# A change to a kernel

A Trainium2 kernel in raw Bass. Each change is traced through the code before it is run; then its result is given, and at the end why.

## The inputs

From the reference program:

~~~python
kernel_name = 'mk_xattn_seq_d2_seqx_r8_e5b3ff'
~~~

The reference program's inputs, by name, type and shape:

~~~text
x: float32 [8, 56, 256]
ctx_2048: float32 [8, 1500, 256]
mask_BxS2_bf1: bool [8, 1500]
L0_xattn_ln1_scale: float32 [256]
L0_xattn_ln1_offset: float32 [256]
L0_xattn_wq1: float32 [256, 2048]
L0_xattn_bq1: float32 [2048]
L0_xattn_wk1: float32 [256, 2048]
L0_xattn_bk1: float32 [2048]
L0_xattn_wv1: float32 [256, 2048]
L0_xattn_bv1: float32 [2048]
L0_xattn_wo1: float32 [2048, 256]
L0_xattn_bo1: float32 [256]
L0_xattn_bias_k1: float32 [1, 1, 16, 128]
L0_xattn_bias_v1: float32 [1, 1, 16, 128]
L0_xattn_ln2_scale: float32 [256]
L0_xattn_ln2_offset: float32 [256]
L0_xattn_wq2: float32 [256, 2048]
L0_xattn_bq2: float32 [2048]
L0_xattn_wk2: float32 [256, 2048]
L0_xattn_bk2: float32 [2048]
L0_xattn_wv2: float32 [256, 2048]
L0_xattn_bv2: float32 [2048]
L0_xattn_wo2: float32 [2048, 256]
L0_xattn_bo2: float32 [256]
L0_xattn_bias_k2: float32 [1, 1, 16, 128]
L0_xattn_bias_v2: float32 [1, 1, 16, 128]
L0_xattn_ln_mlp_scale: float32 [256]
L0_xattn_ln_mlp_offset: float32 [256]
L0_xattn_w_fc1: float32 [256, 1024]
L0_xattn_b_fc1: float32 [1024]
L0_xattn_w_fc2: float32 [1024, 256]
L0_xattn_b_fc2: float32 [256]
L1_xattn_Wq: float32 [256, 256]
L1_xattn_Wk: float32 [256, 256]
L1_xattn_Wv: float32 [256, 256]
L1_xattn_Wo: float32 [256, 256]
L1_xattn_ln_gamma: float32 [256]
L1_xattn_ln_beta: float32 [256]
L1_xattn_gate: float32 [1]
~~~

## The kernel

This version passes the check below. Parts that the changes do not touch are left out, as marked.

~~~python
from contextlib import ExitStack
import concourse.bass as bass
from concourse import mybir
ALU = mybir.AluOpType
ACT = mybir.ActivationFunctionType
F32 = mybir.dt.float32
F16 = mybir.dt.float16
BF16 = mybir.dt.bfloat16
U8 = mybir.dt.uint8
AX_X = mybir.AxisListType.X
B, Q, D, T, H, F = 8, 56, 256, 1500, 16, 1024
P = 128
DC = D // P
NQ = B * Q
R = H * Q
RT = R // P
# ... lines 17 to 19 left out
TILES = B * RT
# ... lines 21 to 24 left out
HPC = 4
WCH = H // HPC
L = 3
KD = 128
KA = D // H
HW = 4
NW = H // HW
WR = HW * Q
WC = HW * KA
W_SCALE = 64.0
# ... lines 35 to 41 left out
VSLOTS = 33
KSLOTS = 6
UNIT = 2 * D
EPS = 1e-5
QK_SCALE = KD ** -0.5 / W_SCALE ** 2
PROB_SCALE = 4096.0
UP = 2.0 ** 14
# ... lines 49 to 60 stand in the diff
    for _n in ("bq", "bk", "bv", "bias_k"):
# ... lines 62 to 68 left out
def build(nc, x_t, ctx_nat, ctx_t, ctx_p, mask, pack, vrows, gate, wq, wk, wv, wo, wkv2, wq2, wo2, w1, w2, scratch, out):
    es = ExitStack()
    with es:
        def sb(name, shape, dt=F32):
            return es.enter_context(nc.sbuf_tensor(name, shape, dt))
        def sem(name):
            return es.enter_context(nc.semaphore(name))
# ... lines 76 to 82 left out
        core = sb("core", [P, (VSLOTS + KSLOTS) * UNIT // 2 + probT_bytes // 4])
# ... lines 84 to 86 left out
        at = 2 * NT * UNIT // 2
# ... lines 88 to 103 left out
        bkd = core[:, at:at + 2 * H].rearrange("p (l h) -> p l h", l=2)
# ... lines 105 to 113 stand in the diff
        nmax = core[:, at:at + 2].rearrange("p (i n) -> p i n", i=2)
        at += 2
        assert at <= (VSLOTS + KSLOTS) * UNIT // 2
        probT = arena.bitcast(F16).rearrange("p (x r) -> p x r", x=2 * NT)
        prob = sb("prob", [P, 2, T + 4])
        WSL = DC * HPC * P
        at = 4 * WSL
# ... lines 121 to 123 left out
        at = 4 * WSL
# ... lines 125 to 128 left out
        av = arena[:, at:at + 2 * D].bitcast(F16).rearrange("p (i n) -> p i n", i=2)
# ... lines 130 to 135 stand in the diff
        xT = sb("xT", [P, DC, NQ])
        pk = sb("pk", [P, NPACK])
# ... lines 138 to 154 left out
        rstd = sb("rstd", [P, B * NT])
        mask8 = sb("mask8", [P, T], U8)
# ... lines 157 to 164 stand in the diff
        at += NT * UNIT
        aph = flat[:, at:at + 2 * TC].bitcast(F16).rearrange("p (i n) -> p i n", i=2)
# ... lines 167 to 169 left out
        wqa = spare[:, 2 * DC * UNIT:4 * DC * UNIT].bitcast(F32).rearrange("p (c w e) -> p c w e", c=DC, w=NW)
        woa = spare[:, 4 * DC * UNIT:6 * DC * UNIT].bitcast(F32).rearrange("p (w e) -> p w e", w=NW)
# ... lines 172 to 181 stand in the diff
        M = SC[:, 5 * 512:6 * 512]
        PV = [es.enter_context(nc.psum_tensor(f"PV{i}", [P, 512], F32)) for i in range(2)]
# ... lines 184 to 187 left out
        wo_half = sem("wo_half")
        var_half = sem("var_half")
        var_sum = sem("var_sum")
        f2_half = sem("f2_half")
# ... lines 192 to 197 stand in the diff
        kv_lo = sem("kv_lo")
# ... lines 199 to 202 left out
        as_max = sem("as_max")
# ... lines 204 to 207 left out
        aph_lo = sem("aph_lo")
        apth_full = [sem(f"apth_full{k}") for k in range(2)]
        aptl_full = [sem(f"aptl_full{k}") for k in range(2)]
        apv_done = sem("apv_done")
# ... lines 212 to 221 stand in the diff
        stage_free = sem("stage_free")
        mask_full = sem("mask_full")
        mask_ready = sem("mask_ready")
        const_ready = sem("const_ready")
# ... lines 226 to 236 left out
        x_ready = sem("x_ready")
        q_mm = sem("q_mm")
        qp_mm = sem("qp_mm")
# ... lines 240 to 247 left out
        m_lo = sem("m_lo")
        w_hi = sem("w_hi")
        w_lo = sem("w_lo")
        in_qo = sem("in_qo")
        aq_mm = sem("aq_mm")
# ... lines 253 to 259 stand in the diff
        max_part = sem("max_part")
# ... lines 261 to 290 left out
        wo_mm = sem("wo_mm")
        f1_mm = sem("f1_mm")
        f2_mm = sem("f2_mm")
        tg_ready = sem("tg_ready")
        out_done = sem("out_done")
        rs_row = sem("rs_row")
        q_hi = sem("q_hi")
        q_lo = sem("q_lo")
# ... lines 299 to 304 left out
        x_biased = sem("x_biased")
# ... lines 306 to 310 left out
        W_Q, W_O = [], []
# ... lines 312 to 321 left out
        def split_of(i):
            n = i // 2
            w = chunks[n][0].shape[1] // 2
            part = slice(i % 2 * w, (i % 2 + 1) * w)
# ... lines 326 to 332 stand in the diff
        SLOT_UNITS = [(4, 5), (6,), (7, 8), (9, 10), (11,), (NT, NT + 1), (NT + 2, NT + 3)]
        SLOT_KEYS = {0: 0, 2: 1, 4: 2, 5: 3}
        SLOT_WINDOWS = {1: (-1, 2), 2: (-1, 3), 4: (0, 0), 6: (0, 1)}
        SLOT_PICKS = {0: (-1, 1), 2: (-1, 2), 3: (-1, 3), 5: (0, 0)}
# ... lines 337 to 339 left out
        def at_slot(table, y):
            b, s = divmod(y, RT)
            if s not in table:
                return None
            back, w = table[s]
            return (b + back, w) if 0 <= b + back < B else None
        def unit_bank(n, y):
            if n < PRE_UNITS:
                return (M, S[1])[n % 2]
            return (TB + [M])[n % NB]
# ... lines 350 to 358 stand in the diff
        def scores_of(y):
            return SC[:, 0:T]
        def col(name, c):
            a = PACK[name] + c
            return pk[:, a:a + 1]
        SETS = ((S[0], S[1], S[2]), (TB[0], TB[1], M))
# ... lines 365 to 374 left out
        def _(sp):
# ... lines 376 to 508 left out
            for y in range(RT * B + 1):
# ... lines 510 to 515 left out
                    piece(2, b + 2, s, False)
# ... lines 517 to 525 stand in the diff
            def link(ins):
                steps[0] += 1
                ins.then_inc(pool_step, 1)
                pool.wait_ge(pool_step, steps[0])
            nc.gpsimd.memset(dmean[:, :], 1.0 / D).then_inc(mean_const, 1)
# ... lines 531 to 536 left out
            for r in TOK_ROWS:
                link(nc.gpsimd.affine_select(out=onehot[:, :], in_=onehot[:, :], compare_op=ALU.not_equal, fill=1.0, base=-r,
                                             pattern=[[-1, H]], channel_multiplier=1))
            link(nc.gpsimd.memset(ident[:, :], 0.0))
            nc.gpsimd.affine_select(out=ident[:, :], in_=ident[:, :], compare_op=ALU.not_equal, fill=1.0, base=0,
                                    pattern=[[-1, P]], channel_multiplier=1).then_inc(const_ready, 1)
            pool.wait_ge(bkd_ready, 1)
            for l in range(2):
                for i in range(2):
                    src = bkd16[:, l, i, :].unsqueeze(2).broadcast_to([P, H, H])
# ... lines 547 to 552 stand in the diff
                if g >= 2:
                    if natural:
                        pool.wait_ge(pv_done, RT * (g - 1))
                    else:
# ... lines 557 to 562 stand in the diff
                    else:
                        w = T * DC // PIECES
                        src = stageT[:, k, :]
# ... lines 566 to 599 stand in the diff
                    pool.wait_ge(ah_mm, H * l)
# ... lines 601 to 621 left out
        def _(pe):
            def mm(o, a, c, start, stop, skip=False):
                return nc.tensor.matmul(o, a, c, start=start, stop=stop, skip_group_check=skip)
            def layer_norm(n, fill):
                if n == 0:
                    pe.wait_ge(in_x, 16)
                for c in range(DC):
                    if n > 0:
                        pe.wait_ge(x_ready, DC * (n - 1) + c + 1)
                    ins = mm(S[2][:, 0:NQ], dmean[:, :], xT[:, c, :], c == 0, c == DC - 1)
# ... lines 632 to 638 stand in the diff
                        ins = mm(VAR[c][0:QP, j:j + 1], sq[:, c, j * QP:(j + 1) * QP], dmean[:, 0:1], True, True)
                    ins.then_inc(var_ready, 1)
                fill(1)
                if n == 0:
                    pe.wait_ge(const_ready, 1)
                pe.wait_ge(rs_ready, n + 1)
                for j in range(NQ // QP):
                    ins = mm(rs[:, j * QP:(j + 1) * QP], std[0:QP, 4 + j:5 + j].broadcast_to([QP, P]),
                             ident[0:QP, 0:QP], True, True)
                ins.then_inc(rs_row, 1)
                fill(2)
            def keep_clock(count):
                for _ in range(count):
                    mm(TB[1][:, 0:P], dmean[:, :], dmean[:, :], True, True)
# ... lines 653 to 671 left out
            def query_projection(l):
                def query(h):
# ... lines 674 to 678 left out
                    if l > 0 or h >= 2:
                        pe.wait_ge(q_lo, H * l + h - 1)
# ... lines 681 to 685 left out
                    ins.then_inc(q_mm, 1)
# ... lines 687 to 696 stand in the diff
                            pe.wait_ge(qp_lo, n - 3)
                        ins = mm3(key_bank(h, c)[:, 0:NQ], lambda i: w[:, i, h % HPC, c * P:(c + 1) * P], q, True, True)
                        ins.then_inc(qp_mm, 1)
                def token_score(h):
                    if l == 0 and h == 0:
                        pe.wait_ge(const_ready, 4)
                    for i in range(2):
                        ins = mm(M[0:2 * H, 0:NQ], bkm[:, l, h, :, :].rearrange("p i g -> p (i g)"), hring[:, h % 4, i, :],
                                 h == 0 and i == 0, h == H - 1 and i == 1)
                    if h == H - 1:
                        ins.then_inc(tok_scores, 1)
                query(0)
                query(1)
                for h in range(H):
                    if h + 2 < H:
                        query(h + 2)
# ... lines 713 to 718 stand in the diff
                b, s = divmod(x, RT)
# ... lines 720 to 761 left out
            def attention(l):
                for x in range(1, TILES + LAG):
                    if x < TILES:
                        scores(l, x)
# ... lines 766 to 771 stand in the diff
                        weigh(l, x - LAG)
            def unit(n, y):
                b, j = divmod(n, NT)
                k = j // JP
                if j % JP == 0:
                    pe.wait_ge(stage_free, 16 * B + PIECES * b + k + 1)
                if n == 0:
                    pe.wait_ge(kv_lo, DC)
                if n < PRE_UNITS and n >= 2:
                    pe.wait_ge(m_lo, n - 1)
                if n == PRE_UNITS:
                    pe.wait_ge(m_lo, PRE_UNITS)
                    pe.wait_ge(aq_lo, NW)
                if n >= PRE_UNITS + NB:
                    pe.wait_ge(m_lo, n - 2)
                i = 0
                for d in range(DC):
                    for ai, wi in PASSES:
                        ins = mm(unit_bank(n, y), ctxA[:, ai, k, d, j % JP * P:(j % JP + 1) * P], wkv[:, wi, d, :],
                                 i == 0, i == 3 * DC - 1)
                        i += 1
                ins.then_inc(m_mm, 1)
# ... lines 794 to 814 left out
            def audio_average(b, w):
# ... lines 816 to 822 stand in the diff
# ... lines 823 to 828 left out
                ins.then_inc(apv_done, 1)
            def audio_attention():
                for y in range(RT * B + 3):
                    if y < RT * B:
                        audio_scores(y)
                    for n in slot_units(y)[0:1]:
                        unit(n, y)
                    if at_slot(SLOT_WINDOWS, y):
# ... lines 837 to 842 stand in the diff
# ... lines 843 to 853 left out
            def output_projection(l):
# ... lines 855 to 873 left out
                for h in range(H):
# ... lines 875 to 879 left out
                    if l == 1 and h == 0:
# ... lines 881 to 883 left out
                        for c in range(DC):
# ... lines 885 to 906 stand in the diff
# ... lines 907 to 910 left out
                    if f == 0:
                        first_product(TB[0][:, 0:NQ], 2, W_M, P).then_inc(f1_mm, 1)
# ... lines 913 to 929 left out
                for f in range(FC):
# ... lines 931 to 933 left out
# ... lines 934 to 951 stand in the diff
            banks = PV + TB
            for w in range(NW):
                for c in range(DC):
                    pe.wait_ge(x_ready, 2 * DC + c + 1)
# ... lines 956 to 965 stand in the diff
        def _(act):
            def table(f):
                nc.scalar.activation(warm[:, :], epsc[:, 0:1], f)
            def layer_norm(n, fill=lambda at: None):
                if n == 0:
                    act.wait_ge(const_ready, 1)
                table(ACT.Sqrt)
                for c in range(DC):
                    act.wait_ge(xc_ready, DC * n + c + 1)
                    nc.scalar.activation(sq[:, c, :], xc[:, c, :], ACT.Square).then_inc(sq_ready, 1)
                fill(0)
                act.wait_ge(var_sum, n + 1)
                nc.scalar.activation(std[0:QP, 8:12], std[0:QP, 0:4], ACT.Sqrt, bias=epsc[0:QP, 0:1])\
                    .then_inc(std_ready, 1)
                fill(1)
                for c in range(DC):
                    act.wait_ge(xn_ready, DC * n + c + 1)
                    nc.scalar.activation(hT[:, 0, c, :], xc[:, c, :], ACT.Identity,
                                         bias=col(f"ln_offset{n}", c)).then_inc(h_hi, 1)
                fill(2)
            def weights_high(i):
# ... lines 987 to 991 left out
                nc.scalar.activation(hi, raw, ACT.Copy, scale=W_SCALE).then_inc(w_hi, 1)
            def query_projection(l):
                for h in range(H + 1):
# ... lines 995 to 1006 stand in the diff
                    if h > 0:
                        for c in range(DC):
                            n = DC * (H * l + h - 1) + c
                            act.wait_ge(qp_mm, n + 1)
                            o = qs16[:, :, 0, c, (h - 1) * Q:h * Q]
                            nc.scalar.activation(o, key_bank(h - 1, c)[:, 0:NQ].rearrange("p (b q) -> p b q", b=B),
                                                 ACT.Copy, scale=QK_SCALE).then_inc(qp_hi, 1)
# ... lines 1014 to 1057 left out
            def unit_high(n, y):
                g = n // JP
                act.wait_ge(m_mm, n + 1)
                if n % JP == 0 and g >= 2:
                    act.wait_ge(kt_full[g % 2], 16 * (g // 2))
                if n >= VSLOTS:
                    act.wait_ge(apv_done, NW * ((n - VSLOTS) // NT + 1))
                nc.scalar.activation(unit_out(n, 0), unit_in(unit_bank(n, y)), ACT.Copy, scale=rstd[:, n:n + 1])\
                    .then_inc(m_hi, 1)
            def audio_exponentiate(y):
                i = y % 2
                act.wait_ge(as_max, y + 1)
                nc.scalar.activation(prob[:, i, 0:T], prob[:, i, 0:T], ACT.Exp, scale=-1.0, bias=mx3[:, i, 0:1],
                                     accum_out=sum3[:, i, 0:1]).then_inc(as_exp, 1)
            def audio_high(y):
                i = y % 2
                act.wait_ge(as_scale, y + 1)
# ... lines 1075 to 1080 stand in the diff
                    .then_inc(mask_sum, 1)
            def mask_addend(b, par):
                act.wait_ge(mask_term, 4 * b + 4)
# ... lines 1084 to 1095 stand in the diff
                        unit_high(n, y)
# ... lines 1097 to 1100 left out
            def output_projection(l):
                act.wait_ge(tok_in, 48 * (l + 1))
                nc.scalar.activation(ptok16, ptok, ACT.Copy, scale=TOK_SCALE).then_inc(ptok_hi, 1)
                for h in range(H):
# ... lines 1105 to 1107 left out
                    nc.scalar.activation(hring[:, h % 4, 0, :], head_bank(h)[:, 0:NQ], ACT.Identity,
                                         bias=col(("bv", l), h)).then_inc(ah_hi, 1)
# ... lines 1110 to 1113 left out
                    if l == 1 and h == 4:
                        for c in range(DC):
                            act.wait_ge(kv_centred, c + 1)
# ... lines 1117 to 1123 stand in the diff
            layer_norm(0, lambda at: [weights_high(2 * W_Q[0] + i) for i in ((0, 1), (2, 3), ())[at]])
# ... lines 1125 to 1128 left out
            layer_norm(1)
# ... lines 1130 to 1141 stand in the diff
            for f in range(FC):
# ... lines 1143 to 1145 left out
                nc.scalar.activation(hid[:, f % 2, :], TB[f % 2][:, 0:NQ], ACT.Gelu, scale=1.0 / W_SCALE,
                                     bias=col("b_fc1", f)).then_inc(f1_act, 1)
# ... lines 1148 to 1166 left out
        def _(dve):
            def layer_norm(n, fill=lambda at: None):
                dve.wait_ge(mean_ready, n + 1)
                for c in range(DC):
                    ins = nc.vector.tensor_tensor(xc[:, c, :], xT[:, c, :], S[2][:, 0:NQ], ALU.subtract)
                    ins.then_inc(xc_ready, 1)
                fill(0)
                dve.wait_ge(var_ready, DC * n + 1)
                nc.vector.tensor_copy(std[0:QP, 0:4], VAR[0][0:QP, 0:4]).then_inc(var_half, 1)
                dve.wait_ge(var_ready, DC * n + DC)
                dve.wait_ge(var_half, n + 1)
                nc.vector.tensor_tensor(std[0:QP, 0:4], VAR[1][0:QP, 0:4], std[0:QP, 0:4], ALU.add).then_inc(var_sum, 1)
                dve.wait_ge(std_ready, n + 1)
                nc.vector.reciprocal(std[0:QP, 4:8], std[0:QP, 8:12]).then_inc(rs_ready, 1)
                fill(1)
                dve.wait_ge(rs_row, n + 1)
                for c in range(DC):
                    nc.vector.scalar_tensor_tensor(xc[:, c, :], xc[:, c, :], col(f"ln_scale{n}", c), rs,
                                                   ALU.mult, ALU.mult).then_inc(xn_ready, 1)
                for c in range(DC):
                    dve.wait_ge(h_hi, DC * n + c + 1)
                    nc.vector.scalar_tensor_tensor(hT[:, 1, c, :], xc[:, c, :], col(f"ln_offset{n}", c),
                                                   hT[:, 0, c, :], ALU.add, ALU.subtract).then_inc(h_ready, 1)
                fill(2)
            def weights_low(i):
                dve.wait_ge(w_hi, i + 1)
                raw, hi, lo = split_of(i)
                nc.vector.scalar_tensor_tensor(lo, raw, W_SCALE, hi, ALU.mult, ALU.subtract).then_inc(w_lo, 1)
            def head_low(h, bank, ready, n, bias, done):
                dve.wait_ge(ready, n)
                nc.vector.scalar_tensor_tensor(hring[:, h % 4, 1, :], bank[:, 0:NQ], bias, hring[:, h % 4, 0, :],
                                               ALU.add, ALU.subtract).then_inc(done, 1)
            def query_projection(l):
                for h in range(H + 1):
                    if h < H:
# ... lines 1202 to 1208 stand in the diff
                    if h > 0:
# ... lines 1210 to 1238 left out
            def output_projection(l):
# ... lines 1240 to 1243 left out
                for h in range(H):
# ... lines 1245 to 1250 left out
                    if l == 1 and h == 0:
                        dve.wait_ge(in_kv, 16)
# ... lines 1253 to 1258 stand in the diff
                            nc.vector.tensor_tensor(kvg[:, c, :], kvg[:, c, :], TB[0], ALU.subtract).then_inc(kv_centred, 1)
                    if l == 1 and h == 5:
                        for c in range(DC):
                            dve.wait_ge(kv_hi, c + 1)
                            nc.vector.scalar_tensor_tensor(wkv[:, 1, c, :], kvg[:, c, :], W_SCALE, wkv[:, 0, c, :],
                                                           ALU.mult, ALU.subtract).then_inc(kv_lo, 1)
# ... lines 1265 to 1307 left out
            def probs_low(t):
# ... lines 1309 to 1312 left out
                nc.vector.scalar_tensor_tensor(ph[:, i, TC:TC + T], prob[:, i, 0:T], UP, ph[:, i, 0:T],
                                               ALU.mult, ALU.subtract).then_inc(ph_lo, 1)
            def unit_low(n, y):
                dve.wait_ge(m_hi, n + 1)
                hi, lo, src = unit_out(n, 0), unit_out(n, 1), unit_in(unit_bank(n, y))
                for i in range(2):
# ... lines 1319 to 1332 stand in the diff
                    ins = nc.vector.bn_stats(stats[:, b, k * JP + j, :], stageN[:, k, j, :])
                ins.then_inc(stats_done, 1)
            def mask_term_of(b):
                dve.wait_ge(mask_sum, b + 1)
                base = 4 * b
# ... lines 1338 to 1345 left out
                dve.wait_ge(mask_term, base + 3)
                nc.vector.tensor_copy(anym[:, 3:4], anym[:, 1:2]).then_inc(mask_term, 1)
            def attention(l):
                for x in range(TILES + LAG + 1):
                    b, s = divmod(x, RT)
# ... lines 1351 to 1357 stand in the diff
                    if 1 <= x <= TILES:
# ... lines 1359 to 1369 stand in the diff
                        bias_stream(f"bo{l}")
                    if x > LAG:
# ... lines 1372 to 1382 stand in the diff
                            dve.wait_ge(mask_ready, b + 1)
# ... lines 1384 to 1425 stand in the diff
                ins = nc.vector.tensor_tensor(bkd[:, l, :], pk[:, a:a + H], pk[:, c:c + H], ALU.subtract)
# ... lines 1427 to 1452 left out
            query_projection(1)
# ... lines 1454 to 1463 stand in the diff
                dve.wait_ge(f1_act, f + 1)
# ... lines 1465 to 1496 left out
            for w in range(NW):
                dve.wait_ge(aq_hi, w + 1)
                nc.vector.scalar_tensor_tensor(qhl[:, w, 1, :], banks[w][:, 0:NQ], -KA ** -0.5, qhl[:, w, 0, :],
                                               ALU.mult, ALU.subtract).then_inc(aq_lo, 1)
                dve.wait_ge(aq_lo, w + 1)
                for h in range(HW):
                    c0 = OFF[w] + (HW * w + h) * Q - BASE[w]
# ... lines 1504 to 1510 stand in the diff
    import numpy as np
# ... lines 1512 to 1526 left out
    def by_rows(w):
        return w.reshape(DC, P, -1).transpose(1, 0, 2).reshape(P, -1)
    def in_rows(v):
        rows = np.zeros((P,) + v.shape[1:], v.dtype)
# ... lines 1531 to 1534 left out
    arrays = {
# ... lines 1536 to 1544 left out
                                   for l in ("1", "2")], axis=1)),
# ... lines 1546 to 1553 stand in the diff
        "w1": a[_L0 + "w_fc1"].reshape(DC, P, 2, F // 2).transpose(2, 1, 0, 3).reshape(2, P, -1),
# ... lines 1555 to 1565 left out
    args.update(wkv2=args.pop("aw_kv"), wq2=args.pop("aw_q"), wo2=args.pop("aw_o"))
# ... lines 1567 to 1570 left out
~~~

## The check

Each version is built for the chip and then run in the instruction-level simulator with its race detector on. The run must end, and the outputs must be finite and agree with the reference within bounds. A version can fail by a data race, a semaphore race, a deadlock, NaN or inf, wrong values, a read of memory that it has not written, or a refusal by the build. The simulator fills memory that was never written with NaN and refuses most reads of bytes that still belong to an earlier tile.

## Change 1, to the kernel above

~~~diff
--- before.py
+++ after.py
@@ -49,12 +49,15 @@
 LAG = 2
 MASKED = 1e30
 FC = F // P
+EARLY = (B - 1) * Q
 WINDOWS = [sorted({r // WR for r in (s * P, s * P + P - 1)}) for s in range(RT)]
 BASE = [w * WR // P * P for w in range(NW)]
 SPAN = [-(-(w + 1) * WR // P) * P - BASE[w] for w in range(NW)]
 OFF = [sum(SPAN[:w]) for w in range(NW + 1)]
 FIRST_TILE = [(w + 1) * WR // P - (1 if (w + 1) * WR % P == 0 else 0) for w in range(NW)]
 LAST_WINDOW = [ws[-1] for ws in WINDOWS]
+STEP = OFF[1] + WR - BASE[1]
+assert all(OFF[w] + w * WR - BASE[w] == w * STEP for w in range(NW))
 PACK = {}
 _at = 0
 for _l in (0, 1):
@@ -105,9 +108,7 @@
         at += 2 * H
         bkd16 = core[:, at:at + 2 * H].bitcast(F16).rearrange("p (l s h) -> p l s h", l=2, s=2)
         at += 2 * H
-        hm8 = core[:, at:at + 2 * HW]
-        at += 2 * HW
-        vbias = core[0:WC, at:at + NW]
+        vbias = core[:, at:at + NW]
         at += NW
         rsum = core[:, at:at + 4].rearrange("p (i n) -> p i n", i=2)
         at += 4
@@ -130,6 +131,7 @@
         hring = prob[:, :, :].rearrange("p i t -> p (i t)")[:, 0:4 * NQ].bitcast(F16)\
             .rearrange("p (k s n) -> p k s n", k=4, s=2)
         hid = prob[:, :, :].rearrange("p i t -> p (i t)")[:, 4 * NQ:6 * NQ].rearrange("p (k n) -> p k n", k=2)
+        wv2 = prob[:, :, :].rearrange("p i t -> p (i t)")[:, 4 * NQ:4 * NQ + DC * UNIT].rearrange("p (c n) -> p c n", c=DC)
         xc = prob[:, 0, 0:DC * NQ].rearrange("p (c n) -> p c n", c=DC)
         sq = prob[:, 1, 0:DC * NQ].rearrange("p (c n) -> p c n", c=DC)
         std = sb("std", [P, NQ])
@@ -157,8 +159,8 @@
         anym = sb("anym", [P, 4])
         tg = sb("tg", [P, 2])
         flat = qc[:, :, :].rearrange("p b n -> p (b n)")
-        qbd = flat[:, 0:2 * OFF[NW]].bitcast(F16).rearrange("p (i s n) -> p i s n", i=2, s=2)
-        at = 2 * OFF[NW]
+        qbd = flat[:, 0:2 * NW * STEP].bitcast(F16).rearrange("p (i s n) -> p i s n", i=2, s=2)
+        at = 2 * NW * STEP
         qhl = flat[:, at:at + NW * NQ].bitcast(F16).rearrange("p (w s n) -> p w s n", w=NW, s=2)
         at += NW * NQ
         kst = flat[:, at:at + NT * UNIT].bitcast(F16).rearrange("p (i j w t) -> p i j w t", i=2, j=NT, w=NW)
@@ -172,10 +174,7 @@
         kvraw = core[:, 0:DC * UNIT].rearrange("p (c e) -> p c e", c=DC)
         kvg = core[:, DC * UNIT:2 * DC * UNIT].rearrange("p (c e) -> p c e", c=DC)
         attnT = small[:, 0:NW * NQ].rearrange("p (w n) -> p w n", w=NW)
-        picked = std[:, 0:2 * WR].rearrange("p (i h q) -> p i h q", i=2, h=HW)
         hm = sb("hm", [P, HW])
-        hms = sb("hms", [P, HW])
-        obias = sb("obias", [P, DC])
         SC = es.enter_context(nc.psum_tensor("SC", [P, 6 * 512], F32))
         S = [SC[:, i * 512:(i + 1) * 512] for i in range(NB)]
         TB = [SC[:, i * 512:(i + 1) * 512] for i in (3, 4)]
@@ -192,6 +191,7 @@
         in_gate = sem("in_gate")
         in_kv = sem("in_kv")
         kv_scaled = sem("kv_scaled")
+        wv2_ready = sem("wv2_ready")
         kv_mean = sem("kv_mean")
         kv_centred = sem("kv_centred")
         kv_hi = sem("kv_hi")
@@ -212,10 +212,9 @@
         attn_ready = sem("attn_ready")
         vb_mm = sem("vb_mm")
         vb_ready = sem("vb_ready")
-        ob_mm = sem("ob_mm")
-        ob_ready = sem("ob_ready")
-        xb_ready = sem("xb_ready")
         aw_mm = sem("aw_mm")
+        ew_mm = sem("ew_mm")
+        y_ready = sem("y_ready")
         in_pack = sem("in_pack")
         w_full = [sem(f"w_full{k}") for k in range(4)]
         stage_full = [sem(f"stage_full{k}") for k in range(4)]
@@ -253,7 +252,6 @@
         aq_hi = sem("aq_hi")
         aq_lo = sem("aq_lo")
         qbd_ready = sem("qbd_ready")
-        picked_ready = sem("picked_ready")
         mask_sum = sem("mask_sum")
         mask_term = sem("mask_term")
         score_ready = sem("score_ready")
@@ -326,7 +324,7 @@
             to = [w16[:, n % 4, s, part] for s in range(2)]
             return [wring[:, n % 4, part]] + to
         HEAD_KV = {1: 0, 2: 1, 3: 2, 4: 3, 5: 4}
-        LN_UNITS = [[0, 1], [2, 3], [4, 5], [6, 7]]
+        LN_UNITS = [[0, 1, 2], [3, 4], [5, 6, 7]]
         FIRST_MLP_UNIT = 8
         MLP_UNITS = [9, 10, 11, 12, 13, 14, 15]
         PRE_UNITS = NT + 4
@@ -350,9 +348,9 @@
         def unit_out(n, half):
             v, k = n % VSLOTS * UNIT, (VSLOTS + n % KSLOTS) * UNIT
             both = core16[:, v:v + 2 * (k - v)].rearrange("p (i n) -> p i n", i=2)[:, :, 0:UNIT]
-            return both.rearrange("p i (w s d) -> p i w s d", w=NW, s=2)[:, :, :, half, :]
+            return both.rearrange("p i (h s d) -> p i h s d", h=H, s=2)[:, :, :, half, :]
         def unit_in(bank):
-            return bank.rearrange("p (i w d) -> p i w d", i=2, w=NW)
+            return bank.rearrange("p (i h d) -> p i h d", i=2, h=H)
         def values(n, w):
             v = n % VSLOTS * UNIT
             return core16[:, v + w * P:v + (w + 1) * P]
@@ -517,9 +515,12 @@
                 if s == 1 and b + 1 < B:
                     mask_load(b + 1)
             for c in range(DC):
-                sp.wait_ge(x_ready, 3 * DC + c + 1)
-                sp.dma_start(out[:, c, :], xT[:, c, :]).then_inc(out_done, 16)
-            sp.wait_ge(out_done, 16 * DC)
+                sp.wait_ge(y_ready, c + 1)
+                sp.dma_start(out[:, c, 0:EARLY], xT[:, c, 0:EARLY]).then_inc(out_done, 16)
+            for c in range(DC):
+                sp.wait_ge(y_ready, DC + c + 1)
+                sp.dma_start(out[:, c, EARLY:NQ], xT[:, c, EARLY:NQ]).then_inc(out_done, 16)
+            sp.wait_ge(out_done, 2 * 16 * DC)
         @block.gpsimd
         def _(pool):
             steps = [0]
@@ -547,6 +548,9 @@
                     ins = nc.gpsimd.affine_select(out=bkm[:, l, :, i, :], in_=src, compare_op=ALU.is_equal, fill=0.0,
                                                   base=0, pattern=[[1, H], [-1, H]], channel_multiplier=0)
                 ins.then_inc(const_ready, 1)
+            def between_weights(n):
+                if n + 4 < 4 * WCH:
+                    pool.wait_ge(w_lo, 2 * W_Q[0] + n + 5)
             def split(g, natural):
                 l, b = divmod(g, B)
                 par = g % 2
@@ -557,6 +561,8 @@
                         pool.wait_ge(score_ready, 3 * RT * (g - 1))
                 for k in range(PIECES):
                     pool.wait_ge(stage_full[k], 16 * slot_uses(l, b, natural))
+                    if g == 0:
+                        between_weights(8 * natural + 2 * k)
                     if natural:
                         src = stageN[:, k, :, :]
                         hi, lo = (nat[:, par, i, k * JP:(k + 1) * JP, :] for i in range(2))
@@ -566,34 +572,37 @@
                         hi, lo = (ctxT[:, par, i, k * w // T, (k * w) % T:(k * w) % T + w] for i in range(2))
                     nc.gpsimd.tensor_copy(hi, src).then_inc(split_hi, 1)
                     pool.wait_ge(split_hi, 8 * g + (4 if natural else 0) + k + 1)
+                    if g == 0:
+                        between_weights(8 * natural + 2 * k + 1)
                     nc.gpsimd.tensor_tensor(lo, src, hi, ALU.subtract).then_inc(stage_free, 1)
-            link(nc.gpsimd.memset(hm8[:, :], 1.0))
-            link(nc.gpsimd.affine_select(out=hm8[:, :], in_=hm8[:, :], compare_op=ALU.is_ge, fill=0.0, base=0,
-                                         pattern=[[-KA, 2 * HW]], channel_multiplier=1))
-            link(nc.gpsimd.affine_select(out=hm8[:, :], in_=hm8[:, :], compare_op=ALU.is_ge, fill=0.0, base=KA - 1,
-                                         pattern=[[KA, 2 * HW]], channel_multiplier=-1))
-            link(nc.gpsimd.tensor_tensor(hm[:, :], hm8[:, 0:HW], hm8[:, HW:2 * HW], ALU.add))
-            nc.gpsimd.tensor_scalar(hms[:, :], hm[:, :], 1.0 / PROB_SCALE, None, ALU.mult).then_inc(const_ready, 1)
+            link(nc.gpsimd.memset(hm[:, :], 1.0))
+            link(nc.gpsimd.affine_select(out=hm[:, :], in_=hm[:, :], compare_op=ALU.is_ge, fill=0.0, base=0,
+                                         pattern=[[-2 * KA, HW]], channel_multiplier=1))
+            nc.gpsimd.affine_select(out=hm[:, :], in_=hm[:, :], compare_op=ALU.is_ge, fill=0.0, base=2 * KA - 1,
+                                    pattern=[[2 * KA, HW]], channel_multiplier=-1).then_inc(const_ready, 1)
             def split_audio(b, k):
                 if b == 0:
                     pool.wait_ge(score_ready, 3 * RT * (2 * B - 1))
                 else:
                     pool.wait_ge(m_mm, NT * (b - 1) + JP * (k + 1))
                 pool.wait_ge(stage_full[k], 16 * slot_uses(2, b, False))
+                if b >= 2:
+                    between_tiles(RT * (b - 2) + 2 + k)
                 hi, lo = (ctxA[:, i, k, :, :].rearrange("p c t -> p (c t)") for i in range(2))
                 nc.gpsimd.tensor_copy(hi, stage[:, k, :]).then_inc(ta_hi, 1)
                 pool.wait_ge(ta_hi, PIECES * b + k + 1)
                 nc.gpsimd.tensor_tensor(lo, stage[:, k, :], hi, ALU.subtract).then_inc(stage_free, 1)
             def spread_queries(b):
-                pool.wait_ge(aq_lo, NW)
                 if b >= 2:
                     pool.wait_ge(as_score, RT * (b - 1))
-                for w in range(NW):
-                    for h in range(HW):
-                        c0 = OFF[w] + (HW * w + h) * Q - BASE[w]
-                        ins = nc.gpsimd.tensor_scalar(qbd[:, b % 2, :, c0:c0 + Q], qhl[:, w, :, b * Q:(b + 1) * Q],
-                                                      hm[:, h:h + 1], None, ALU.mult)
+                rows = qbd[:, b % 2, :, :].rearrange("p s (w n) -> p s w n", w=NW)
+                q = qhl[:, :, :, b * Q:(b + 1) * Q].rearrange("p w s q -> p s w q")
+                for h in range(HW):
+                    between_tiles(RT * (b - 1) + h // 2)
+                    ins = nc.gpsimd.tensor_scalar(rows[:, :, :, h * Q:(h + 1) * Q], q, hm[:, h:h + 1], None, ALU.mult)
                 ins.then_inc(qbd_ready, 1)
+            def between_tiles(y):
+                pool.wait_ge(aph_lo, max(1, y))
             def spread_values(l):
                 pool.wait_ge(bvd_ready, 1)
                 if l > 0:
@@ -632,7 +641,7 @@
                 ins.then_inc(mean_ready, 1)
                 fill(0)
                 if n == 2:
-                    pe.wait_ge(ob_ready, 1)
+                    pe.wait_ge(vb_ready, 1)
                 for c in range(DC):
                     pe.wait_ge(sq_ready, DC * n + c + 1)
                     for j in range(NQ // QP):
@@ -687,10 +696,10 @@
                 def through_keys(h):
                     w = weights_in(W_Q[l] + h // HPC * 2 + 1).rearrange("p s (j n) -> p s j n", j=HPC)
                     q = lambda i: hring[:, h % 4, i, :]
-                    if h % 2 == 0:
-                        pe.wait_ge(q_lo, H * l + h + 2)
+                    pe.wait_ge(q_lo, H * l + h + 1)
+                    if h % 2 == 1:
+                        token_score(h - 1)
                         token_score(h)
-                        token_score(h + 1)
                     for c in range(DC):
                         n = DC * (H * l + h) + c
                         if n >= 4:
@@ -713,6 +722,8 @@
                     if h >= H - 2:
                         pe.wait_ge(qp_lo, DC * (H * l + H - 4) + h - (H - 2) + 1)
                         scores(l, 0, h - (H - 2))
+                    if h == H - 2:
+                        pe.wait_ge(q_lo, H * (l + 1))
                     through_keys(h)
                 scores(l, 0, NB - 1)
             def scores(l, x, only=None):
@@ -766,6 +777,7 @@
                     if x == TILES + LAG - 1:
                         pe.wait_ge(ptok_done, TILES * (l + 1))
                         nc.tensor.transpose(TB[0][0:TILES, 0:P], ptokc[:, :], ident[:, :]).then_inc(tok_turned, 1)
+                        keep_clock(4)
                         for h in range(HEADS_IN_TAIL):
                             head(l, h)
                     if x >= LAG:
@@ -816,7 +828,7 @@
                 n = NW * b + w
                 y = RT * b + FIRST_TILE[w]
                 if n >= 2:
-                    pe.wait_ge(picked_ready, n - 1)
+                    pe.wait_ge(attn_ready, n - 1)
                 if w == 0:
                     pe.wait_ge(m_lo, NT * (b + 1))
                 for i in range(2):
@@ -837,6 +849,13 @@
                         audio_average(*at_slot(SLOT_WINDOWS, y))
                     for n in slot_units(y)[1:]:
                         unit(n, y)
+                    if y - RT * (B - 1) in (4, 5):
+                        early_output(y - RT * (B - 1) - 4)
+            def early_output(m):
+                pe.wait_ge(attn_ready, NW * (B - 1))
+                for w in range(NW):
+                    ins = mm(TB[m][:, 0:EARLY], woa[:, w, m * P:(m + 1) * P], attnT[:, w, 0:EARLY], w == 0, w == NW - 1)
+                ins.then_inc(ew_mm, 1)
             def head(l, h):
                 last = RT * (B - 1) + ((h + 1) * Q - 1) // P
                 for i in range(2):
@@ -885,22 +904,14 @@
                             ins = mm(TB[0], dmean[:, :], kvg[:, c, :], c == 0, c == DC - 1)
                         ins.then_inc(kv_mean, 1)
                     if l == 1 and h == H - 2:
-                        pe.wait_ge(in_qo, 32)
                         pe.wait_ge(kv_centred, DC)
+                        pe.wait_ge(wv2_ready, 1)
                         for w in range(NW):
                             for c in range(DC):
-                                ins = mm(TB[0][0:WC, w:w + 1], kvraw[:, c, w * WC:(w + 1) * WC], col("beta", c),
-                                         c == 0, c == DC - 1)
+                                ins = mm(TB[0][:, w:w + 1], wv2[:, c, w * P:(w + 1) * P], col("beta", c), c == 0, c == DC - 1)
                         ins.then_inc(vb_mm, 1)
-                    if l == 1 and h == H - 1:
-                        pe.wait_ge(vb_ready, 1)
-                        for m in range(DC):
-                            for w in range(NW):
-                                ins = mm(TB[0][:, m:m + 1], woa[0:WC, w, m * P:(m + 1) * P], vbias[:, w:w + 1],
-                                         w == 0, w == NW - 1)
-                        ins.then_inc(ob_mm, 1)
             def ln_units(at):
-                for n in LN_UNITS[at + 1]:
+                for n in LN_UNITS[at]:
                     unit(n, None)
             def mlp():
                 def hidden(f):
@@ -934,18 +945,16 @@
                     if f < len(MLP_UNITS):
                         unit(MLP_UNITS[f], None)
             pe.wait_ge(mean_const, 1)
-            keep_clock(10)
-            layer_norm(0, lambda at: keep_clock((4, 2, 5)[at]))
+            keep_clock(7)
+            layer_norm(0, lambda at: keep_clock((5, 4, 6)[at]))
             query_projection(0)
             attention(0)
             output_projection(0)
-            keep_clock(3)
-            layer_norm(1, lambda at: keep_clock((5, 2, 4)[at]))
+            keep_clock(1)
+            layer_norm(1, lambda at: keep_clock((5, 3, 6)[at]))
             query_projection(1)
             attention(1)
             output_projection(1)
-            for n in LN_UNITS[0]:
-                unit(n, None)
             layer_norm(2, ln_units)
             mlp()
             pe.wait_ge(in_qo, 32)
@@ -956,10 +965,11 @@
                     ins = mm(banks[w][:, 0:NQ], wqa[:, c, w, :], xT[:, c, :], c == 0, c == DC - 1)
                 ins.then_inc(aq_mm, 1)
             audio_attention()
+            pe.wait_ge(as_max, RT * B)
             for w in range(NW):
                 pe.wait_ge(attn_ready, NW * (B - 1) + w + 1)
                 for m in range(DC):
-                    ins = mm(S[m][:, 0:NQ], woa[:, w, m * P:(m + 1) * P], attnT[:, w, :], w == 0, w == NW - 1)
+                    ins = mm((M, S[0])[m][:, 0:Q], woa[:, w, m * P:(m + 1) * P], attnT[:, w, EARLY:NQ], w == 0, w == NW - 1)
                     if w == NW - 1:
                         ins.then_inc(aw_mm, 1)
         @block.scalar
@@ -995,12 +1005,12 @@
                     if h < H:
                         act.wait_ge(q_mm, H * l + h + 1)
                         if h >= 4:
-                            act.wait_ge(qp_mm, DC * (H * l + h - 3))
+                            act.wait_ge(qp_mm, DC * (H * l + h - 3) + 1 - h % 2)
                         nc.scalar.activation(hring[:, h % 4, 0, :], TB[h % 2][:, 0:NQ], ACT.Identity,
                                              bias=col(("bq", l), h)).then_inc(q_hi, 1)
                     if h + 4 < 4 * WCH:
                         weights_high(2 * W_Q[l] + h + 4)
-                    if h == H - 1:
+                    if h == H:
                         act.wait_ge(tok_scores, l + 1)
                         nc.scalar.activation(tok_hl[:, 0, :], M[0:2 * H, 0:NQ], ACT.Copy, scale=QK_SCALE)\
                             .then_inc(tok_hi, 1)
@@ -1075,6 +1085,14 @@
                 if y >= 2:
                     act.wait_ge(apth_full[i], 16 * (y // 2))
                 nc.scalar.activation(aph[:, i, 0:T], prob[:, i, 0:T], ACT.Copy, scale=rsc[:, y % 4, 1:2]).then_inc(aph_hi, 1)
+            def pick_average(b, w):
+                n = NW * b + w
+                act.wait_ge(apv_done, n + 1)
+                for h in range(HW):
+                    own = slice(2 * KA * h, 2 * KA * (h + 1))
+                    ins = nc.scalar.activation(attnT[own, w, b * Q:(b + 1) * Q], PV[w % 2][own, h * Q:(h + 1) * Q],
+                                               ACT.Identity, scale=1.0 / PROB_SCALE, bias=vbias[own, w:w + 1])
+                ins.then_inc(attn_ready, 1)
             def mask_row(b, par):
                 act.wait_ge(mask_full, 16 * b + 16)
                 nc.scalar.activation(maskb[:, par, :], mask8[:, :], ACT.Copy, accum_out=anym[:, 0:1])\
@@ -1084,12 +1102,14 @@
                 nc.scalar.activation(maskb[:, par, :], mask8[:, :], ACT.Identity, scale=-MASKED,
                                      bias=anym[:, 3:4]).then_inc(mask_ready, 1)
             def audio_attention():
-                for y in range(RT * B + 1):
+                for y in range(RT * B + 4):
                     b, s = divmod(y, RT)
-                    if y > 0:
+                    if 0 < y <= RT * B:
                         audio_high(y - 1)
                     for n in slot_units(y - 1)[1:]:
                         unit_high(n, y)
+                    if at_slot(SLOT_PICKS, y):
+                        pick_average(*at_slot(SLOT_PICKS, y))
                     if b < B:
                         audio_exponentiate(y)
                     for n in slot_units(y)[0:1]:
@@ -1117,7 +1137,7 @@
                             nc.scalar.activation(wkv[:, 0, c, :], kvg[:, c, :], ACT.Copy, scale=W_SCALE).then_inc(kv_hi, 1)
                     if l == 1 and h == H - 1:
                         act.wait_ge(vb_mm, 1)
-                        nc.scalar.activation(vbias[:, :], TB[0][0:WC, 0:NW], ACT.Copy).then_inc(vb_ready, 1)
+                        nc.scalar.activation(vbias[:, :], TB[0][:, 0:NW], ACT.Copy, scale=0.5).then_inc(vb_ready, 1)
                     if h + 6 < 4 * WCH + 4:
                         weights_high(2 * W_O[l] + h + 6)
             act.wait_ge(in_pack, 32)
@@ -1130,12 +1150,8 @@
             query_projection(1)
             attention(1)
             output_projection(1)
-            act.wait_ge(ob_mm, 1)
-            nc.scalar.activation(obias[:, :], TB[0][:, 0:DC], ACT.Copy).then_inc(ob_ready, 1)
-            for n in LN_UNITS[0]:
-                unit_high(n, None)
             def ln_units(at):
-                for n in LN_UNITS[at + 1]:
+                for n in LN_UNITS[at]:
                     unit_high(n, None)
             layer_norm(2, ln_units)
             table(ACT.Gelu)
@@ -1202,7 +1218,7 @@
                         head_low(h, TB[h % 2], q_hi, H * l + h + 1, col(("bq", l), h), q_lo)
                     if h + 4 < 4 * WCH:
                         weights_low(2 * W_Q[l] + h + 4)
-                    if h == H - 1:
+                    if h == H:
                         dve.wait_ge(tok_hi, l + 1)
                         nc.vector.scalar_tensor_tensor(tok_hl[:, 1, :], M[0:2 * H, 0:NQ], QK_SCALE, tok_hl[:, 0, :],
                                                        ALU.mult, ALU.subtract).then_inc(tok_ready, 1)
@@ -1253,6 +1269,11 @@
                         for c in range(DC):
                             nc.vector.tensor_scalar(kvg[:, c, :], kvraw[:, c, :], col("gamma", c), None, ALU.mult)\
                                 .then_inc(kv_scaled, 1)
+                        for c in range(DC):
+                            ins = nc.vector.tensor_copy(
+                                wv2[:, c, :].rearrange("p (h s k) -> p h s k", h=H, s=2),
+                                kvraw[:, c, 0:D].rearrange("p (h k) -> p h k", h=H).unsqueeze(2).broadcast_to([P, H, 2, KA]))
+                        ins.then_inc(wv2_ready, 1)
                     if l == 1 and h == 2:
                         dve.wait_ge(kv_mean, 1)
                         for c in range(DC):
@@ -1319,14 +1340,6 @@
                     ins = nc.vector.scalar_tensor_tensor(lo[:, i, :, :], src[:, i, :, :], rstd[:, n:n + 1], hi[:, i, :, :],
                                                          ALU.mult, ALU.subtract)
                 ins.then_inc(m_lo, 1)
-            def pick_average(b, w):
-                n = NW * b + w
-                dve.wait_ge(apv_done, n + 1)
-                nc.vector.tensor_tensor(picked[:, w % 2, :, :], PV[w % 2][:, 0:WR].rearrange("p (h q) -> p h q", h=HW),
-                                        hms[:, :].unsqueeze(2).broadcast_to([P, HW, Q]), ALU.mult).then_inc(picked_ready, 1)
-                dve.wait_ge(picked_ready, n + 1)
-                nc.vector.tensor_reduce(attnT[:, w, b * Q:(b + 1) * Q], picked[:, w % 2, :, :].rearrange("p h q -> p q h"),
-                                        AX_X, ALU.add).then_inc(attn_ready, 1)
             def context_stats(b, k):
                 dve.wait_ge(stage_full[k], 16 * slot_uses(1, b, True))
                 for j in range(JP):
@@ -1351,7 +1364,7 @@
                     g, t = B * l + b, TILES * l + x
                     if x < TILES:
                         maximum(t, 0)
-                    if x == 1:
+                    if x in (1, TILES - 1):
                         maximum(t, 1)
                         maximum(t, 2)
                         row_maximum(t)
@@ -1359,11 +1372,14 @@
                         total(t - 1)
                         probs_low(t - 1)
                         inverse(t - 1)
-                    if x < TILES and x != 1:
+                    if x == TILES:
+                        for i in range(2):
+                            weights_low(2 * W_O[l] + i)
+                    if x < TILES and x not in (1, TILES - 1):
                         maximum(t, 1)
                     if 1 <= x <= TILES:
                         scales(t - 1)
-                    if x < TILES and x != 1:
+                    if x < TILES and x not in (1, TILES - 1):
                         maximum(t, 2)
                         row_maximum(t)
                     if x == LAG + 1:
@@ -1372,11 +1388,26 @@
                         average_low(t - LAG - 1)
                     if x < TILES and s >= 3 and B - 1 <= g < 2 * B - 1:
                         context_stats(g - B + 1, s - 3)
-                    if x >= TILES and x < TILES + LAG:
-                        for i in ((0, 1), (2, 3, 4, 5))[x - TILES]:
+                    if x == TILES + LAG - 1:
+                        for i in range(2, 6):
                             weights_low(2 * W_O[l] + i)
+            def add_output(l):
+                dve.wait_ge(x_biased, l + 1)
+                for c in range(DC):
+                    if c == 0:
+                        dve.wait_ge(wo_half, l + 1)
+                    else:
+                        dve.wait_ge(wo_mm, H * (l + 1))
+                    nc.vector.scalar_tensor_tensor(xT[:, c, :], PV[c][:, 0:NQ], W_SCALE ** -2, xT[:, c, :],
+                                                   ALU.mult, ALU.add).then_inc(x_ready, 1)
+            def add_audio(banks, ready, n0, n1):
+                dve.wait_ge(tg_ready, 1)
+                for c in range(DC):
+                    dve.wait_ge(ready, c + 1)
+                    nc.vector.scalar_tensor_tensor(xT[:, c, n0:n1], banks[c][:, 0:n1 - n0], tg[:, 1:2], xT[:, c, n0:n1],
+                                                   ALU.mult, ALU.add).then_inc(y_ready, 1)
             def audio_attention():
-                for y in range(RT * B + 4):
+                for y in range(RT * B + 1):
                     b, s = divmod(y, RT)
                     if b < B:
                         if s == 0:
@@ -1384,42 +1415,16 @@
                         audio_minimum(y)
                     if 0 < y <= RT * B:
                         audio_low(y - 1)
+                    if y == RT * B:
+                        add_audio(TB, ew_mm, 0, EARLY)
                     for n in slot_units(y - 1)[1:]:
                         unit_low(n, y)
                     if b < B:
                         audio_scale(y)
                     for n in slot_units(y)[0:1]:
                         unit_low(n, y)
-                    if at_slot(SLOT_PICKS, y):
-                        pick_average(*at_slot(SLOT_PICKS, y))
                     if s == 4 and b + 1 < B:
                         mask_term_of(b + 1)
-                    if y == 1:
-                        dve.wait_ge(ob_ready, 1)
-                        dve.wait_ge(tg_ready, 1)
-                        dve.wait_ge(aq_mm, NW)
-                        nc.vector.tensor_scalar(obias[:, :], obias[:, :], tg[:, 1:2], None, ALU.mult).then_inc(xb_ready, 1)
-                    if y == 2:
-                        dve.wait_ge(xb_ready, 1)
-                        for c in range(DC):
-                            nc.vector.tensor_scalar(xT[:, c, :], xT[:, c, :], obias[:, c:c + 1], None, ALU.add)\
-                                .then_inc(xb_ready, 1)
-            def add_output(l):
-                if l < 2:
-                    dve.wait_ge(x_biased, l + 1)
-                else:
-                    dve.wait_ge(xb_ready, 1 + DC)
-                for c in range(DC):
-                    sc = W_SCALE ** -2 if l < 2 else tg[:, 1:2]
-                    if l == 2:
-                        dve.wait_ge(aw_mm, c + 1)
-                    elif c == 0:
-                        dve.wait_ge(wo_half, l + 1)
-                    else:
-                        dve.wait_ge(wo_mm, H * (l + 1))
-                    o = PV[c] if l < 2 else S[c]
-                    nc.vector.scalar_tensor_tensor(xT[:, c, :], o[:, 0:NQ], sc, xT[:, c, :],
-                                                   ALU.mult, ALU.add).then_inc(x_ready, 1)
             dve.wait_ge(in_pack, 32)
             for l in range(2):
                 a, c = PACK["bias_k", l], PACK["bk", l]
@@ -1454,10 +1459,8 @@
             attention(1)
             output_projection(1)
             add_output(1)
-            for n in LN_UNITS[0]:
-                unit_low(n, None)
             def ln_units(at):
-                for n in LN_UNITS[at + 1]:
+                for n in LN_UNITS[at]:
                     unit_low(n, None)
             layer_norm(2, ln_units)
             for f in range(FC):
@@ -1504,7 +1507,7 @@
                     ins = nc.vector.tensor_scalar(qbd[:, 0, :, c0:c0 + Q], qhl[:, w, :, 0:Q], hm[:, h:h + 1], None, ALU.mult)
                 ins.then_inc(qbd_ready, 1)
             audio_attention()
-            add_output(2)
+            add_audio((M, S[0]), aw_mm, EARLY, NQ)
 _L0 = "L0_xattn_"
 _L1 = "L1_xattn_"
 def kernel(**inputs):
@@ -1546,8 +1549,8 @@
         "gate": a[_L1 + "gate"].reshape(1, 1),
         "wq0": by_model_rows(a[_L0 + "wq1"]), "wq1": by_model_rows(a[_L0 + "wq2"]),
         "aw_kv": by_rows(np.concatenate([a[_L1 + "Wv"].T, a[_L1 + "Wk"].T], axis=1)),
-        "aw_q": by_rows(np.tile(a[_L1 + "Wq"].T.reshape(D, NW, 1, WC), (1, 1, 2, 1)).reshape(D, NW * P)),
-        "aw_o": np.tile(a[_L1 + "Wo"].T.reshape(NW, 1, WC, D), (1, 2, 1, 1)).transpose(1, 2, 0, 3).reshape(P, NW * D),
+        "aw_q": by_rows(np.tile(a[_L1 + "Wq"].T.reshape(D, H, 1, KA), (1, 1, 2, 1)).reshape(D, NW * P)),
+        "aw_o": np.tile(a[_L1 + "Wo"].T.reshape(NW, HW, 1, KA, D), (1, 1, 2, 1, 1)).transpose(1, 2, 3, 0, 4).reshape(P, NW * D),
         "wk0": by_head_rows(a[_L0 + "wk1"].T), "wk1": by_head_rows(a[_L0 + "wk2"].T),
         "wv0": by_model_rows(a[_L0 + "wv1"]), "wv1": by_model_rows(a[_L0 + "wv2"]),
         "wo0": by_head_rows(a[_L0 + "wo1"]), "wo1": by_head_rows(a[_L0 + "wo2"]),
~~~

### Trace

1. Hunks in order.
   - Constants: `EARLY` = 392, `STEP` and an assert. `hm8` goes; `vbias = core[:, at:at + NW]` widens to 128 partitions. `wv2` is new, over `prob`.
   - `qbd` is sized by `NW * STEP`. `picked`, `hms`, `obias` go. Semaphores `wv2_ready`, `ew_mm`, `y_ready` come; `ob_*`, `xb_ready`, `picked_ready` go.
   - `LN_UNITS` has three groups. `unit_out`/`unit_in` interleave hi and lo per head. Output DMAs are split at `EARLY`.
   - Pool: `between_weights`, `between_tiles`, `hm` built directly, `spread_queries` with strided rows.
   - PE: token scores shifted, `early_output`, vb from `wv2`, the ob product gone, final product in `(M, S[0])`.
   - ACT: `pick_average` moves here with `bias=vbias[own, w:w + 1]`; `tok_hl` at `h == H`. DVE: `wv2` copy, `weights_low` order, `add_audio`. Host: `aw_q`, `aw_o` by head.

2. `STEP`. WR = 4*56 = 224. BASE = 0, 128, 384, 640; SPAN = 256, 384, 384, 256; OFF = 0, 256, 640, 1024, 1280. STEP = 256+224-128 = 352. For w=2: 640+448-384 = 704; w=3: 1024+672-640 = 1056. The assert holds. `qbd` ends at 2*1408 words, 256 more than before; the size of `qc` is left out, so no sum is formed.

3. `wv2` spans words 1792 to 2816 of `prob` (3008 words), so it fits. DVE writes it at h == 0 of layer 1 from `kvraw[:, c, 0:D]`, the Wv half, after `in_kv`. PE reads it after `wv2_ready`. `sq` (words 1504 to 2400) overlaps, but ACT writes it only after its own `act.wait_ge(vb_mm, 1)`. Closed.

4. vb: `TB[0][:, w:w + 1]` is filled in 128 partitions. ACT copies it with scale 0.5 into `vbias`. Hi and lo rows each carry half, and `aw_o` repeats rows for both, so the sum is right. `layer_norm(2)` on PE now waits `vb_ready` before the variance products, which covers ACT's read of TB[0].

5. `LN_UNITS`. fill(0): units 0, 1, 2; unit 2 waits `m_lo` 1, which comes from ACT's and DVE's fill(0), needing only unit 0. fill(1): units 3, 4 wait `m_lo` 2, 3. fill(2): units 5, 6, 7 wait 4, 5, 6. Every producer stands no later in its own list, so no cycle arises.

6. ACT `pick_average`: `own` starts at 0, 32, 64, 96 with 32 partitions; source PSUM, destination SBUF, bias an SBUF [32,1]. Legal. PE's window n waits `attn_ready` n-1, so PV[w % 2] is released. Picks come at y=56, 58, 59 for b=7; the ACT loop of 60 reaches them. PE's windows at y=55, 57, 58 precede them in turn.

7. `early_output` at y = 53, 54 writes TB[0], TB[1]. The last unit, 95, is issued in batch 6, and `audio_average(7, 0)` at y=53 has already waited `m_lo` 96, so DVE has finished with TB. `attn_ready` 28 covers columns 0:392. The final product waits `as_max` 56, so S[0] has been read. `y_ready` reaches DC then 2*DC, matching SP. Closed.

8. `vbias` was formerly read only by PE in `output_projection(1)` for the removed ob product. It is now read by every pick to the end. Does anything else own those bytes by then? `at` starts at 2*12*512/2 = 6144 words of `core`, and the assert bounds it by 39*256 = 9984. `unit_out` writes `core16[:, v:...]` with v = n % 33 * 512 fp16 and K slots from 33 to 38: together words 0 to 9984. The definition of `core16` is left out, but the 39 slots match the front part of `core` that the assert bounds, and `arena` appears to be the rest. So `vbias` lies inside a V slot from 24 upward, or inside a K slot. Nothing printed excludes it from the ring, and hi plus lo fill a whole slot.

9. When is it overwritten? K slots are written by units 0 to 5 in `layer_norm(2)`. V slots 24 to 32 are written by units 24 to 32: at y=5 unit 24 starts, and by y=10 unit 32 has been written. Pick (0,0) at y=5 precedes unit 24 on ACT, but picks from batch 1 on read fp16 product pairs as an fp32 bias. The values are therefore wrong on every schedule.

10. Is the overwriting also unordered with the reads? Take unit 30, first in slot y=8. DVE does `unit_low(30, 8)` after `audio_scale(8)`. ACT at y=9 waits `as_scale` 9 in `audio_high(8)`, then `apv_done` 3 in pick (0,2). `as_scale` 9 precedes `unit_low(30)`. PE's window 2 at y=8 follows unit 30, which waits `m_lo` 28 only. So nothing orders DVE's write of unit 30's lo half before ACT's read of `vbias`. Unit 32 likewise: `unit_high(32)` is issued at y=10 immediately before pick (0,3), while `unit_low(32)` only waits `m_hi`.

11. How general is it? Within a batch the unordered positions (offsets 4 to 15) are 6, 7, 8, 11, 14, 15. For K slots the residue pairs are (4,10), (5,11), (6,12), (7,13), (8,14), (9,15); all but the first contain one. For V slots, units s, s+33, s+66: slot 24 reaches 90 (offset 6), 25 reaches 91 (7), 26 gives 14, 27 gives 15, 29 reaches 62 (14), 30 to 32 give 6 to 8; only 28 has none among 28, 61, 94. Nearly any position meets an unordered unit.

12. Which engine writes the four words depends on the offset, whose lines (88 to 103) are left out. In a lo block it is DVE against ACT, a cross-engine race. In a hi block it is ACT's own write followed by ACT's read with no wait between that covers the write; the Trainium skill's Vector page measures a ScalarE accumulator output, used as the next op's `scale`, read stale when no semaphore stands between, so same-engine order is no cover there. The code itself waits on own semaphores, for example `dve.wait_ge(var_half, n + 1)`.

13. Pool waits: `between_tiles` asks `aph_lo` at most 7*(b-1)+1 for spread b, reached during batch b-1 without the new queries. `between_weights` asks `w_lo` that DVE yields in `query_projection(0)`. No cycle is visible in the printed lines.

14. Ranking: the bias column lives in bytes that the unit ring reuses. The overwrite makes values wrong surely, but the comparison comes at the end, while the unordered write beside a pick is met during the run. The forecast is a data race on `vbias` between `unit_low`/`unit_high` and `pick_average`, with wrong values as the second choice should the detector find the offset ordered.

Verdict before the run: it fails with a data race (chance of passing: 10 in 100).

### Result

The version failed with a data race.

~~~text
RaceCondition: Single-core race (core 0)
WRITE(core) without proper synchronization with prior op READ(core) which is Activation instruction #856, but this WRITE is only synchronized with Activation instructions through #855.
Prior Instruction I-15445 : ACT Activation wait:S[apv_done]>=2 out=[dt.float32@small_set+448:[[1792, 32], [1, 56]]] in=[dt.float32@PV1_set:[[512, 32], [1, 56]], dt.float32@core_set+9465:[[20736, 32], [1, 1]], 0.000244140625, 0] func=ActivationFunctionType.Identity 
Current Instruction I-19210 : DVE TensorScalarPtr out=[dt.float16@core_set+18448:[[41472, 128], [32, 16], [1, 16]]] in=[dt.float32@SC_set+1792:[[3072, 128], [1, 256]], dt.float32@rstd_set+27:[[96, 128], [1, 1]], dt.float16@core_set+18432:[[41472, 128], [32, 16], [1, 16]]] op0=AluOpType.mult reverse0=False op1=AluOpType.subtract reverse1=False apply_transpose=False is_tensor_scalar_addr=False is_scalar_tensor_tensor=True is_tensor_tensor_scan=False negate_second_output=False  update:S[m_lo]++1
~~~

## Trying a fix

Steps 8 to 10 found it. `core_set+9465` is `vbias` column 1 (fp16 18930), read by the pick waiting `apv_done` 2; `rstd_set+27` is unit 27, whose `unit_low` writes K slot 36 from 18448. The column needs storage outside the ring.

~~~diff
--- before.py
+++ after.py
@@ -109,6 +109,4 @@
         bkd16 = core[:, at:at + 2 * H].bitcast(F16).rearrange("p (l s h) -> p l s h", l=2, s=2)
         at += 2 * H
-        vbias = core[:, at:at + NW]
-        at += NW
         rsum = core[:, at:at + 4].rearrange("p (i n) -> p i n", i=2)
         at += 4
@@ -176,4 +174,5 @@
         attnT = small[:, 0:NW * NQ].rearrange("p (w n) -> p w n", w=NW)
         hm = sb("hm", [P, HW])
+        vbias = sb("vbias", [P, NW])
         SC = es.enter_context(nc.psum_tensor("SC", [P, 6 * 512], F32))
         S = [SC[:, i * 512:(i + 1) * 512] for i in range(NB)]
~~~

With its own tensor, `vbias` is written once, before `vb_ready`, and no unit can reach it. PE's wait on `vb_ready` and the later `apv_done` order that write before every pick. The four words replace the removed `hms` and `obias`, six words, so space should hold. Dropping `at += NW` only moves `rsum` and later attention scratch down. The remaining risk is a later race in the moved picks or the split output that this stop hid. Chance of passing: 85 in 100.

The patched version passed the check.

The run confirms that the reported race is gone and that no other fault which this check can find was hidden behind it; the patched version was not run on a chip. The patch cures the fault: unit writes and bias reads no longer touch the same bytes, so no wait is added. It gives up no overlap and no part of the change, only four more words per partition outside `core`. The forecast's word count and its order before the picks hold.

## Why change 1 failed

The rule is the detector's: a write needs an ordering after the earlier read of the same bytes. Here the change set it off by making `pick_average` read `vbias` until the end.

Before the change `vbias` stood eight words further on, behind `hm8`, and only PE's removed `obias` product read it; ACT waited `ob_mm` before any unit.

A chip would be harmed too: by the code, units 3, 9, 15 and 21 overwrite the bias before even the first pick, whatever the race does.

The trace in hindsight. The forecast was right. Steps 8 to 11 decided it: the aliased column, the reuse by units, and the missing order; step 11 lists offset 15, and unit 27 is 12 + 15.

Step 9 is false in "picks from batch 1 on": with base word 9464 the column is in K slot 36, written by unit 3 in `layer_norm(2)`, so pick (0,0) already reads overwritten bytes.

Step 6, "Picks come at y=56, 58, 59 for b=7", omits pick (7,0) at y = 54.

Steps 8 and 12 rested on left-out offset and `core16` lines; the message settles both, a lo block written by DVE. The wrong values ranked second are absent from the patched version.

To carry over. When a change makes a small column carved from a shared buffer live longer, list every later writer of that buffer's bytes, ring slots included, and check that the last new read is ordered before the first of them.
